# A change to a kernel

A Trainium2 kernel in raw Bass. Each change is traced through the code before it is run; then its result is given, and at the end why.

## The inputs

The reference program's inputs, by name, type and shape:

~~~text
x: float32 [32, 128, 2048]
itok_B_1_7: int32 [32]
itok_B_1_14: int32 [32]
L0_cond_weight: float32 [2048, 2048]
L0_cond_bias: float32 [2048]
L0_cond_lora_a_weights: float32 [8, 16, 2048]
L0_cond_lora_b_weights: float32 [8, 2048, 16]
L0_cond_scaling_factors: float32 [8]
L1_cond_weight: float32 [16, 2048, 2048]
~~~

## The kernel

This version passes the check below. Parts that the changes do not touch are left out, as marked.

~~~python
from contextlib import ExitStack
import concourse.bass as bass
from concourse import mybir
F32 = mybir.dt.float32
F32R = mybir.dt.float32r
I32 = mybir.dt.int32
ALU = mybir.AluOpType
P = 128
NB = 32
T = 16
HT = 8
G = 4
NG = 4
NQ = 8
NA = 8
RANK = 16
NW = 16
C1 = 4
PART = (1, 0, 3, 2)
NU = 8
K = 7
LORA_K = (2, 3, 5, 6)
LATE_K = (2, 5, 6)
NRAW = 8
# ... lines 25 to 47 stand in the diff
                if k in LATE_K:
# ... lines 49 to 56 stand in the diff
                for u in range(NU):
                    for j in range(3):
                        blocks.append(("S", g, h, kc, u, j))
                        if held:
# ... lines 61 to 67 stand in the diff
        g, k, o = index
        if g and k in (1, 4, 5, 6):
            return [("scratch", k, o)]
        return [[("w0", o, 0)],
                [("w0", o, 0), ("w0", o + HT, 0), ("w0", o + HT, 1)],
                [("w0", o, 1)],
                [("w0", o + HT, 1)],
# ... lines 75 to 97 stand in the diff
        return [("w1",) + index]
    return []
def saved(kind, index):
    return (kind == "W" and index[0] == 0 and index[1] in (1, 4, 5, 6)) or (kind == "X" and index[1] == 1)
def pool_steps(kind, index):
    if kind == "W":
        g, k, o = index
        steps = []
        if g == 0:
            steps = {1: ["sub"], 4: ["sub"], 5: ["sub"], 6: ["add"]}.get(k, [])
        if k in (0, 3) or (g == 0 and k in (4, 6)):
# ... lines 109 to 122 stand in the diff
    for b in blocks:
        ts.append(now)
# ... lines 125 to 131 stand in the diff
        if b[0] == "S" and slots[n - 1][0] != "S":
            last[NWS:] = [at[bs_done[i], b[1], LORA_K[2 + i], HT - 1] for i in range(2)]
        count = 0 if n and (b[0] == "S") != (slots[n - 1][0] == "S") else count
        slot_of[b] = count % (NS if b[0] == "S" else NWS)
        prior_of[b] = last[slot_of[b]]
        last[slot_of[b]] = at[b[:5] + (2,)] if b[0] == "S" and b[5] == 1 else at[b]
        count += 1
    def half_of(g, k):
        return (g + k) % 2
    def unit_of(g, s):
# ... lines 142 to 148 stand in the diff
    def y_done(g, h, u):
        if h == 1:
            return at["S", g, 0, C1 - 1, u, 2]
        return at["W", g, 6 if u >= 4 else 5, HT - 1]
    splits = []
    for n, b in enumerate(slots):
        free = te[prior_of[b]] if prior_of[b] is not None else -100.0
        key = max(free + 0.2, ts[at[b]] - LEAD[b[0]])
        splits.append(((-100.0, -38.5)[n] if n < 2 else key, ts[at[b]], b[0], b[1:]))
# ... lines 158 to 164 stand in the diff
                    splits += [(-42.0 + b, need, "XH", (0, b)), (-38.0 + b, need, "XH", (1, b))]
                    continue
                key = free + 0.3 + (need - free) * (b + 0.2) / 4.6
                splits.append((key, need, "X", (g, k, b)))
        for h in range(2):
            for u in range(NU):
                free, need = te[y_done(g, h, u)], ts[at["S", g, h, 0, u, 0]]
                if h == 1:
                    key = free + 3.0
                elif u < 4:
                    key = free + 4.0 + 9.0 * u
                else:
                    key = free + 1.5 + 3.0 * (u - 4)
                splits.append((key, need, "Y", (g, h, u)))
        for i, k in enumerate(LORA_K):
            for q in range(2):
# ... lines 181 to 214 stand in the diff
    dadd_no = {number["W", 0, 1, o]: o + 1 for o in range(HT)}
    def tile_done(g, k, o, part=0):
        return at["LB" if k in (2, 5) or (k == 6 and part) else "W", g, k, o]
    evictions = sorted((te[tile_done(g, k, o, part)], part, (g, k, o, part)) for g in range(NG) for k in range(1, K)
                       for o in range(HT) for part in range(2 if k in (4, 6) else 1))
    ev_no = {what: i + 1 for i, (_, _, what) in enumerate(evictions)}
    def out_no(g, h, kc, b):
        return ((g * 2 + h) * C1 + kc) * G + b
    with ExitStack() as ctx:
        def sb(name, shape, dt=F32):
            return ctx.enter_context(nc.sbuf_tensor(name, shape, dt))
        def sem(name):
            return ctx.enter_context(nc.semaphore(name))
        ops = sb("ops", [P, 2 * HT, 2, 512], F32R)
        cb = sb("cb", [P, 4, HT, 512])
        ws = sb("ws", [P, NS, 2, 1024], F32R)
        raw = sb("raw", [P, NRAW, 1024])
        lows = sb("lows", [P, G * P], F32R)
        ost = sb("ost", [P, NOST, 512])
        eye_s = sb("eye_s", [P, P])
        bias_s = sb("bias_s", [P, T])
# ... lines 236 to 244 stand in the diff
        ids_f = first[0:NB, 384:384 + IDS]
        row_f, index_row = ids_f[:, 0:NB + 1], ids_f[:, NB + 1:2 * NB + 2]
        index_col, id14_col = ids_f[:, 2 * NB + 1:2 * NB + 2], ids_f[:, NB:NB + 1]
        id7_col = ids_f[:, 2 * NB + 2:2 * NB + 3]
# ... lines 249 to 251 left out
        base, pair, key = (first[0:NB, c:c + NB + 1] for c in (704, 740, 776))
        below, put, ones = (first[0:NB, c:c + NB] for c in (812, 844, 876))
        rank, odd_i = first[0:NB, 908:909], first[0:NB, 912:912 + NB + 1].bitcast(I32)
        bank = [ctx.enter_context(nc.psum_tensor(f"acc{i}", [P, 512], F32)) for i in range(8)]
        acca = bank[7]
        s_const = sem("s_const")
        s_eye = sem("s_eye")
        s_ids = sem("s_ids")
        s_ones = sem("s_ones")
        s_key = sem("s_key")
        s_count = sem("s_count")
        s_put = sem("s_put")
        s_order = sem("s_order")
# ... lines 265 to 270 stand in the diff
        s_hi = sem("s_hi")
        s_lo = sem("s_lo")
        s_mm = sem("s_mm")
        s_ev0 = sem("s_ev0")
        s_v = sem("s_v")
        s_low = sem("s_low")
        s_ev1 = sem("s_ev1")
        s_out = [sem(f"s_out{i}") for i in range(NOST)]
# ... lines 279 to 290 stand in the diff
            if b[0] in ("W", "LB"):
# ... lines 292 to 297 stand in the diff
        for n, (key_, _, kind, index) in enumerate(splits):
            scalar_tasks.append((key_, n, "hi", index))
# ... lines 300 to 309 stand in the diff
                    for part in range(2 if k in (4, 6) else 1):
                        vector_tasks.append((te[tile_done(g, k, o, part)] + 0.5, part, "ev0", (g, k, o, part)))
            for h in range(2):
                for kc in range(C1):
# ... lines 314 to 318 left out
        scalar_tasks.sort(key=lambda t: t[:2])
        vector_tasks.sort(key=lambda t: t[:2])
        stores.sort()
        def load_order(eng, what, q, first=0, last=G):
            top = (NB, NW, NA, 2)[what]
            lo, hi = (G * q + first, G * q + last) if what < 3 else (q, q + 1)
            _, values = nc.values_load_multi_w_load_instructions(
                order_i[0:1, what, lo:hi], engines=[eng.engine], min_val=0, max_val=top - 1)
            return values
        def load_flags(eng, what, top):
            _, values = nc.values_load_multi_w_load_instructions(
                order_i[0:1, what, 0:NQ], engines=[eng.engine], min_val=0, max_val=top)
# ... lines 331 to 338 stand in the diff
            registers = {}
            def order(q, what):
                if (what, q) not in registers:
                    registers.pop((what, q - 4 if what == 0 else q - 2), None)
                    registers[what, q] = load_order(eng, what, q)
                return registers[what, q]
            eng.dma_start(ids_i, ids).then_inc(s_ids, 16)
            eng.dma_start(eye_s[:], eye).then_inc(s_eye, 16)
            def store(i, where):
                g, h, kc, b = where
                batch = order(2 * g + h, 0)[b]
                eng.wait_ge(s_ev1, i + 1)
                eng.dma_start(out[bass.ds(batch, 1), :, PART[kc] * 512:PART[kc] * 512 + 512].rearrange("a p n -> (a p) n"),
                              ost[:, i % NOST, :]).then_inc(s_out[i % NOST], 16)
            def save(n):
                kind, index = splits[n][2:4]
                r, _ = saves[n]
                if n in dadd_no:
                    eng.wait_ge(s_dadd, dadd_no[n])
                else:
                    eng.wait_ge(s_pool, pool_no[n, len(pool_steps(kind, index)) - 1])
                dst = w0_sums[sum_of[index[1]], index[2]] if kind == "W" else x_sums[index[0], index[2]]
                eng.dma_start(dst, raw[:, place[r], :]).then_inc(s_save[place[r]], 16)
            stored, waiting, ordered, batches = 0, [], False, []
            for r in range(len(place)):
                n, i, what = split_of[r]
                while waiting and raws[waiting[0]][-1][0] + SAVE_AFTER <= r:
                    save(waiting.pop(0))
                if prior[r] is not None:
                    m, j, _ = split_of[prior[r]]
                    while stored < len(stores) and stores[stored][0] <= splits[m][0]:
# ... lines 370 to 377 stand in the diff
                        else:
                            eng.wait_ge(s_pool, pool_no[m, j])
                    else:
                        eng.wait_ge(s_lo, m + 1)
                        if m in saves:
                            eng.wait_ge(s_save[place[r]], saves[m][1])
# ... lines 384 to 393 stand in the diff
                        eng.dma_start(raw[:, second, :], w0[1, 0]).then_inc(s_raw[second], 16)
                elif what[0] == "scratch":
# ... lines 396 to 419 stand in the diff
                    for b in range(2):
                        src = bt[bass.ds(order(2 * g + h, 2)[2 * q + b], 1), :, oh * 1024:(oh + 1) * 1024]
                        eng.dma_start(dst[RANK * b:RANK * (b + 1)], src.rearrange("a r n -> (a r) n"))\
                            .then_inc(done, 16)
                else:
                    _, g, h, kc, u, j = what
                    q = 2 * g + h
# ... lines 427 to 445 stand in the diff
                steps = pool_steps(kind, index)
                if kind == "X" and index == (0, 1, 0):
                    eng.wait_ge(s_lo, x_split(0, 0) + 1)
# ... lines 449 to 454 stand in the diff
                                r = raws[n][i + j][0]
                                eng.wait_ge(s_raw[place[r]], landed[r])
                        if i:
                            eng.wait_ge(s_pool, pool_no[n, i - 1])
                        a, b = raw_tile(n, i), raw_tile(n, i + 1)
                        eng.tensor_tensor(b, b, a, ALU.subtract if step == "sub" else ALU.add).then_inc(s_pool, 1)
# ... lines 461 to 463 left out
                    if i:
                        eng.wait_ge(s_pool, pool_no[n, i - 1])
                    else:
                        eng.wait_ge(s_raw[place[r]], landed[r])
# ... lines 468 to 475 stand in the diff
                            v = t[:, 512 * s2 + P * (c + s2):512 * s2 + P * (c + s2) + P]
# ... lines 477 to 490 stand in the diff
                v, hi, lo = cube(g, h, u), ops[:, k:k + 2, 0, :], ops[:, k:k + 2, 1, :]
# ... lines 492 to 512 stand in the diff
            return [(v, hi)], [(v, hi, lo)]
# ... lines 514 to 520 stand in the diff
                load_first(eng, 0, 2 + b, batches[b])
            for _, n, what, index in scalar_tasks:
                if what == "ev1":
                    g, h, kc, b = index
                    if n >= NOST:
                        eng.wait_ge(s_out[n % NOST], 16 * (n // NOST))
                    eng.wait_ge(s_mm, at["S", g, h, kc, NU - 1, max(0, b - 1)] + 1)
                    eng.copy(ost[:, n % NOST, :], l1_bank(h, kc, b)[:]).then_inc(s_ev1, 1)
                    continue
                if what == "ev0":
# ... lines 531 to 536 stand in the diff
                kind = splits[n][2]
                if n in dadd_no:
                    eng.wait_ge(s_dadd, dadd_no[n])
                elif pool_steps(kind, index):
                    eng.wait_ge(s_pool, pool_no[n, len(pool_steps(kind, index)) - 1])
                elif raws[n]:
# ... lines 543 to 550 stand in the diff
                elif kind == "X":
                    m = half_done(*index[:2])
                    if m is not None:
                        eng.wait_ge(s_mm, m + 1)
                elif kind == "Y":
                    g, h, u = index
                    eng.wait_ge(s_mm, y_done(g, h, u) + 1)
# ... lines 558 to 566 left out
                for src, hi in split_views(n)[0]:
                    ins = eng.copy(hi, src)
                ins.then_inc(s_hi, 1)
        @block.vector
        def _(eng):
# ... lines 572 to 594 left out
            eng.tensor_scalar(put, places, rank[:, 0:1], None, ALU.is_equal).then_inc(s_key, 1)
            eng.tensor_copy(wide, id7_col.to_broadcast([NB, P])).then_inc(s_key, 1)
            eng.wait_ge(s_put, 1)
            eng.tensor_copy(order_i[:, 0:2, :].rearrange("p k b -> p (k b)"), acca[0:1, 128:128 + 2 * NB])\
                .then_inc(s_order, 1)
            eng.wait_ge(s_put, 2)
            eng.tensor_copy(sorted_f[:], bank[6][:, 0:NB]).then_inc(s_order, 1)
            eng.wait_ge(s_order, 2)
            eng.tensor_copy(order_i[:, 2, :], sorted_f[0:1]).then_inc(s_order, 1)
            quads = order_i[:, 1, :].rearrange("p (q b) -> p q b", b=G)
            eng.tensor_tensor(order_i[:, 3, 0:NQ], quads[:, :, 2], quads[:, :, 3], ALU.not_equal)\
                .then_inc(s_order, 1)
# ... lines 607 to 623 stand in the diff
                    r = raws[n][2][0]
                    eng.wait_ge(s_raw[place[r]], landed[r])
                    a, b = raw_tile(n, 1), raw_tile(n, 2)
                    eng.tensor_tensor(b, b, a, ALU.add).then_inc(s_dadd, 1)
                    continue
                if what == "low":
                    g, i = n // 2, n % 2
# ... lines 631 to 651 stand in the diff
                    g, k, o, part = index
                    acc = bank_of(("W", g, k, o))[:]
                    c11, c21, c12, c22 = (cb[:, i, o, :] for i in range(4))
                    lo_bias, hi_bias = bias_s[:, o:o + 1], bias_s[:, HT + o:HT + o + 1]
                    if k in (1, 2):
                        eng.wait_ge(s_v, g * HT + o + 1)
                    if g and (k, part) in ((1, 0), (3, 0), (4, 0)):
                        h, u = {1: (1, 0), 3: (0, 4), 4: (1, 4)}[k]
                        eng.wait_ge(s_lo, number["Y", g - 1, h, u + o // 2] + 1)
# ... lines 661 to 667 left out
                    if k == 1:
                        ins = eng.tensor_tensor(c12, acc, c11, ALU.add)
                    elif k == 2:
                        ins = eng.scalar_tensor_tensor(out=c11, in0=acc, scalar=lo_bias, in1=c11,
                                                       op0=ALU.add, op1=ALU.add)
                    elif k == 3:
                        ins = eng.scalar_tensor_tensor(out=c21, in0=acc, scalar=hi_bias, in1=c12,
# ... lines 675 to 690 left out
                for src, hi, lo in split_views(n)[1]:
                    ins = eng.tensor_tensor(lo, src, hi, ALU.subtract)
                ins.then_inc(s_lo, 1)
        @block.tensor
        def _(eng):
            eng.wait_ge(s_ones, 2)
            eng.wait_ge(s_key, 2)
            for side in range(2):
                c = (NB + 1) * side
                eng.matmul(acca[0:NB, c:c + NB], ones, near[:, side, :], start=True, stop=True)
                ins = eng.matmul(acca[0:NB, c + NB:c + NB + 1], near[:, side, :], ones[:, 0:1], start=True, stop=True)
            ins.then_inc(s_count, 1)
            eng.wait_ge(s_key, 10)
            eng.matmul(acca[0:1, 128:128 + NB], index_col, put, start=True, stop=True)
            eng.matmul(acca[0:1, 128 + NB:128 + 2 * NB], id14_col, put, start=True, stop=True).then_inc(s_put, 1)
            eng.wait_ge(s_key, 11)
            eng.matmul(bank[6][:, 0:NB], wide, put, start=True, stop=True).then_inc(s_put, 1)
            eng.wait_ge(s_hi, 1)
            for i in range(WARM):
                eng.matmul(bank[0][:], ws[:, 0, 0, 0:P], ws[:, 0, 0, 0:512], start=True, stop=True)
            for blk in blocks:
                if blk == ("W", 0, 0, 2):
                    eng.wait_ge(s_order, 4)
# ... lines 714 to 733 stand in the diff
                    n, h, acc = slot_of[blk], HT * half_of(g, k), bank_of(blk)[:]
                    if o == 0 and k not in (2, 5):
                        eng.wait_ge(s_lo, x_split(g, k, 0) + 1)
                    eng.wait_ge(s_lo, number[blk] + 1)
                    if k == 6:
                        if o >= 4:
                            eng.wait_ge(s_ev0, ev_no[g, 6, o - 4, 1])
                        elif g:
                            eng.wait_ge(s_ev1, out_no(g - 1, 1, 3, o) + 1)
                    elif k == 0 and o < 3:
                        if g:
                            eng.wait_ge(s_ev1, out_no(g - 1, 1, 2, o) + 1)
# ... lines 746 to 751 left out
                    for t in range(HT):
                        wh, wl = ws[:, n, 0, P * t:P * t + P], ws[:, n, 1, P * t:P * t + P]
                        xh, xl = ops[:, h + t, 0, :], ops[:, h + t, 1, :]
                        if g == k == o == 0 and t == 4:
                            eng.wait_ge(s_lo, x_split(g, k) + 1)
                        eng.matmul(acc, wh, xh, start=(t == 0), stop=False)
                        eng.matmul(acc, wh, xl, start=False, stop=False)
                        if t == HT - 1 and k == 3:
                            i = LORA_K.index(k)
                            if o == 0:
# ... lines 762 to 768 stand in the diff
                elif blk[0] == "LB":
                    _, g, k, o = blk
                    acc, i = bank_of(blk)[:], LORA_K.index(k)
                    if o == 0:
                        eng.wait_ge(s_lo, max(number["BS", g, i, q] for q in range(2)) + 1)
                        eng.wait_ge(s_low, 4 * g + 2 * (i // 2) + 2)
                    if k == 6:
# ... lines 776 to 782 stand in the diff
                    _, g, h, kc, u, j = blk
                    c = h * C1 + kc
                    if u == 0:
                        for b in ((0, 1), (2,), (3,))[j]:
                            if c >= 2:
                                eng.wait_ge(s_ev1, out_no(g, (c - 2) // C1, (c - 2) % C1, b) + 1)
# ... lines 789 to 792 left out
                            else:
                                eng.wait_ge(s_low, 4 * g + 4)
# ... lines 795 to 798 left out
                    for s2 in range(2):
# ... lines 800 to 805 left out
                        for b in ((0, 1), (2,), (3,))[j]:
                            acc = l1_bank(h, kc, b)[:]
                            yh, yl = (ops[:, unit, w, P * b:P * b + P] for w in range(2))
                            begin, end = u == 0 and s2 == 0, u == NU - 1 and s2 == 1
                            eng.matmul(acc, yh, wh, start=begin, stop=False)
                            eng.matmul(acc, yh, wl, start=False, stop=False)
                            ins = eng.matmul(acc, yl, wh, start=False, stop=end)
                    ins.then_inc(s_mm, 1)
def kernel(x, itok_B_1_7, itok_B_1_14, L0_cond_weight, L0_cond_bias, L0_cond_lora_a_weights,
# ... lines 815 to 817 left out
    from concourse.bass_utils import run_bass_kernel_spmd as run
    c = np.ascontiguousarray
    x = np.asarray(x)
# ... lines 821 to 830 stand in the diff
        "bt": c(np.asarray(L0_cond_lora_b_weights).transpose(0, 2, 1)),
        "bias": c(np.asarray(L0_cond_bias).reshape(T, P).T),
# ... lines 833 to 840 stand in the diff
    aps = {name: nc.dram_tensor(name, a.shape, mybir.dt.from_np(a.dtype), kind="ExternalInput").ap()
           for name, a in arrays.items()}
    o = nc.dram_tensor("out", (NB, P, T * P), F32, kind="ExternalOutput").ap()
# ... lines 844 to 846 left out
~~~

## The check

Each version is built for the chip and then run in the instruction-level simulator with its race detector on. The run must end, and the outputs must be finite and agree with the reference within bounds. A version can fail by a data race, a semaphore race, a deadlock, NaN or inf, wrong values, a read of memory that it has not written, or a refusal by the build. The simulator fills memory that was never written with NaN and refuses most reads of bytes that still belong to an earlier tile.

## Change 1, to the kernel above

~~~diff
--- before.py
+++ after.py
@@ -25,23 +25,26 @@
 NWS = 4
 NS = 6
 NOST = 4
-LB0 = 3
+LA_AT = 6
 IDS = 5 * NB + 3
 STEP = 2048.0
 WARM = 9
+CONST_AT = 14
 MM = 0.2267
-LEAD = {"W": 8.0, "LA": 8.0, "S": 13.0}
+LEAD = {"W": 8.0, "S": 13.0}
 SAVE_AFTER = 5
 def plan_blocks():
     blocks = []
     held = []
     for g in range(NG):
         for k in range(K):
-            if k in (2, 5):
-                blocks.append(("LA", g, 1 if k == 2 else 3))
+            if k == 2:
+                blocks += [("LA", g, 1), ("LA", g, 3)]
             late = []
             for o in range(HT):
                 blocks.append(("W", g, k, o))
+                if (k, o) == (0, LA_AT):
+                    blocks += [("LA", g, 0), ("LA", g, 2)]
                 if held:
                     blocks += held
                     held = []
@@ -49,8 +52,6 @@
                     late.append(("LB", g, k, o))
                     if o:
                         blocks.append(late.pop(0))
-            if k in (0, 4):
-                blocks.append(("LA", g, 0 if k == 0 else 2))
             held += late
         for h in range(2):
             for kc in range(C1):
@@ -61,7 +62,7 @@
                             blocks += held
                             held = []
     return blocks
-COST = {"W": 24 * MM, "LA": 16 * MM, "LB": 0.24}
+COST = {"W": 24 * MM, "LA": 2.1, "LB": 0.24}
 LORA_COST = 0.24
 def raws_of(kind, index):
     if kind == "W":
@@ -75,23 +76,16 @@
                 [("w0", o + HT, 0), ("w0", o, 0)],
                 [("scratch", 1, o), ("w0", o, 1)],
                 [("w0", o + HT, 0), ("w0", o + HT, 1)]][k]
-    if kind == "XH":
-        return [("x", 0, 0, index[1], 0)] if index[0] == 0 else []
     if kind == "X":
         g, k, b = index
-        b11, b21, b12, b22 = (("x", g, h, b, i) for h in range(2) for i in range(2))
-        return [[b11],
-                [b12, b22, b11],
-                [b21],
-                [("t2", g, b), b21],
+        b11, _, b12, b22 = (("x", g, h, b, i) for h in range(2) for i in range(2))
+        return [[],
+                [b22],
+                [],
+                [("t2", g, b)],
                 [b12, b22],
                 [b22],
                 [b11, b12]][k]
-    if kind == "LA":
-        g, i = index
-        if i == 3:
-            return [("a0", g, 1, 0), ("a0", g, 1, 1)]
-        return [("a0", g, i // 2, i % 2)]
     if kind == "BS":
         return [("bt",) + index]
     if kind == "S":
@@ -109,14 +103,12 @@
             steps = steps + ["eye"]
         return steps
     if kind == "X":
-        return {1: ["sub", "add"], 3: ["sub"], 4: ["sub"], 6: ["sub"]}.get(index[1], [])
-    if kind == "LA":
-        return {2: ["neg"], 3: ["add"]}.get(index[1], [])
+        return {1: ["minus", "plus"], 3: ["less"], 4: ["sub"], 6: ["sub"]}.get(index[1], [])
     if kind == "S":
         g, h, kc, u, j = index
         return ["eye2"] if u // 2 == PART[kc] else []
     return []
-def program(nc, xt, a0, w0, w1, bt, bias, ids, half, scal, eye, out):
+def program(nc, xt, a0, w0, w1, bt, bias, ids, scal, eye, out):
     blocks = plan_blocks()
     at = {b: n for n, b in enumerate(blocks)}
     ts, te, now = [], [], 0.0
@@ -125,7 +117,7 @@
         now += COST[b[0]] if b[0] != "S" else (12 if b[5] == 0 else 6) * MM
         now += LORA_COST if b[0] == "W" and b[2] == 3 else 0.0
         te.append(now)
-    slots = [b for b in blocks if b[0] in ("W", "LA", "S")]
+    slots = [b for b in blocks if b[0] in ("W", "S")]
     bs_done = ["LB", "LB"]
     slot_of, prior_of, last, count = {}, {}, [None] * NS, 0
     for n, b in enumerate(slots):
@@ -142,7 +134,7 @@
         return (HT * ((g + 1) % 2) if s < HT else HT * (g % 2)) + s % HT
     def half_done(g, k):
         if k >= 2:
-            return at["LA", g, (k - 2) // 2] if k in (2, 6) else at["W", g, k - 2, HT - 1]
+            return at["W", g, k - 2, HT - 1]
         if g == 0:
             return None
         return at["S", g - 1, 1, C1 - 1, 3 if k == 0 else NU - 1, 2]
@@ -158,7 +150,7 @@
     for g in range(NG):
         for k in range(K):
             n = half_done(g, k)
-            need = ts[at["LA", g, 1 if k == 2 else 3] if k in (2, 5) else at["W", g, k, 0]]
+            need = ts[at["LA", g, 1] if k == 2 else at["W", g, k, 0]]
             free = te[n] if n is not None else -42.0 + 45.0 * k
             for b in range(G):
                 if g == k == 0:
@@ -181,34 +173,56 @@
                 need = ts[at["W", g, k, 0]]
                 splits.append((need - 16.0 + q, need, "BS", (g, i, q)))
     splits.sort()
+    splits_key = {(kind, *index): key for key, _, kind, index in splits}
     number = {(kind, *index): n for n, (_, _, kind, index) in enumerate(splits)}
     def x_split(g, k, part=1):
         if g == k == 0:
             return max(number["XH", part, b] for b in range(G))
         return max(number["X", g, k, b] for b in range(G))
-    place, prior, landed, raws = [], [], [], {}
+    place, prior, landed, raws, ring = [], [], [], {}, 0
     owner = [None] * NRAW
     fills = [0] * NRAW
     saves, save_count = {}, [0] * NRAW
     pool_no, pool_total = {}, 0
-    for n, (_, _, kind, index) in enumerate(splits):
+    extra = [(-41.0, ("first",))]
+    for g in range(NG):
+        la_key = 14.0
+        if g:
+            la_key = te[at["S", g - 1, 1, C1 - 1, NU - 1, 2]] + 8.0
+            begin = ts[at["S", g - 1, 1, 0, 0, 0]]
+            extra += [(begin + 20.0 + 8.0 * b + 32.0 * n, ("x", g, i, b, 0)) for n, i in enumerate((1, 3, 2))
+                      for b in range(G)]
+        else:
+            extra += [(splits_key["X", 0, i % 2 + 1, b] - 0.1, ("x", 0, i, b, 0)) for i in (2, 3) for b in range(G)]
+        extra.append((la_key, ("la", g, 0)))
+        extra.append((te[at["LA", g, 2]] + 0.6, ("la", g, 1)))
+        extra += [(te[at["W", g, 1, 2]] + 4.0 * b, ("x", g, 1, b, 1)) for b in range(G)]
+    extra.sort()
+    split_of = {}
+    for n, (key_, _, kind, index) in enumerate(splits):
+        while extra and extra[0][0] <= key_:
+            split_of[len(place)] = (-1, 0, extra.pop(0)[1])
+            place.append(None)
+            prior.append(None)
+            landed.append(0)
         raws[n] = []
         for what in raws_of(kind, index):
             r = len(place)
-            k = r % NRAW
+            k = ring % NRAW
+            ring += 1
             place.append(k)
             prior.append(owner[k])
-            fills[k] += 16 * {"a0": G, "bt": 2}.get(what[0], 1)
+            fills[k] += 16 * (2 if what[0] == "bt" else 1)
             landed.append(fills[k])
             raws[n].append((r, what))
             owner[k] = r
         if saved(kind, index):
-            save_count[raws[n][-1][0] % NRAW] += 16
-            saves[n] = (raws[n][-1][0], save_count[raws[n][-1][0] % NRAW])
+            k = place[raws[n][-1][0]]
+            save_count[k] += 16
+            saves[n] = (raws[n][-1][0], save_count[k])
         for step, what in enumerate(pool_steps(kind, index)):
             pool_total += 1
             pool_no[n, step] = pool_total
-    split_of = {}
     for n in raws:
         for i, (r, what) in enumerate(raws[n]):
             split_of[r] = (n, i, what)
@@ -236,9 +250,8 @@
         sorted_f = sb("sorted_f", [P, NB])
         order_i = sb("order_i", [1, 4, NB], I32)
         mask = sb("mask", [P, NB])
-        part_s = sb("part_s", [P, NB])
-        half_s = sb("half_s", [P, NB])
-        scal_s = sb("scal_s", [P, NA])
+        tiny = sb("tiny", [NB, 2])
+        scal_s = sb("scal_s", [P, 2 * NA])
         first = cb[:, 3].rearrange("p o n -> p (o n)")
         wide = first[0:NB, 0:P]
         ids_i = first[0:NB, 128:128 + IDS].bitcast(I32)
@@ -265,6 +278,8 @@
         s_mask = sem("s_mask")
         s_first = [sem(f"s_first{b}") for b in range(G)]
         s_raw = [sem(f"s_raw{i}") for i in range(NRAW)]
+        s_x = [[sem(f"s_x{i}_{b}") for b in range(G)] for i in range(1, 4)]
+        s_la = [sem(f"s_la{j}") for j in range(2)]
         s_save = [sem(f"s_save{i}") for i in range(NRAW)]
         s_pool = sem("s_pool")
         s_dadd = sem("s_dadd")
@@ -279,12 +294,19 @@
         w0_sums = nc.dram_tensor("w0_sums", (4, HT, P, 1024), F32).ap()
         x_sums = nc.dram_tensor("x_sums", (NG, G, P, 1024), F32).ap()
         sum_of = {1: 0, 4: 1, 5: 2, 6: 3}
+        def la(j, b, t):
+            c = 256 * (b % 2) + 32 * t
+            return ost[:, 2 * j + b // 2, c:c + 32]
+        def xt_tile(i, b):
+            return cb[:, i, 2 * b:2 * b + 2, :].rearrange("p t n -> p (t n)")
+        def x_ready(eng, i, b, fill):
+            eng.wait_ge(s_x[i - 1][b], 16 * fill)
         def raw_tile(n, i):
             kind, index = splits[n][2:4]
             t = raw[:, place[raws[n][i][0]], :]
             if kind == "BS":
                 return t[0:2 * RANK]
-            return t[:, 0:512] if kind == "LA" else t
+            return t
         def cube(g, h, u):
             return cb[:, 2 * h + u // 4, 2 * u % HT:2 * u % HT + 2, :]
         def bank_of(b):
@@ -292,6 +314,8 @@
                 _, g, k, o = b
                 return bank[o % 4] if k == 6 else bank[4 + (HT * k + o) % 3]
             return None
+        def acca_of(h, b):
+            return (bank[3] if h else acca)[32 * b:32 * b + 32, P * b:P * b + P]
         def l1_bank(h, kc, b):
             return bank[(0 if (h * C1 + kc) % 2 else 4) + b]
         scalar_tasks, vector_tasks, stores = [], [], []
@@ -300,10 +324,10 @@
             vector_tasks.append((key_ + 1.2, n, "lo", index))
             if n in dadd_no:
                 vector_tasks.append((key_ - 0.5, n, "dadd", index))
-        vector_tasks.append((50.0, 0, "mask", None))
+        vector_tasks.append((26.0, 0, "mask", None))
         for g in range(NG):
-            for i in range(2):
-                vector_tasks.append((te[at["LA", g, 2 * i + 1]] + 0.2, 2 * g + i, "low", None))
+            vector_tasks.append((te[at["LA", g, 1]] + 0.2, 2 * g, "low", None))
+            vector_tasks.append((te[at["W", g, 3, HT - 1]] + 0.2, 2 * g + 1, "low", None))
             for o in range(HT):
                 scalar_tasks.append((te[at["W", g, 0, o]] + 0.5, g * HT + o, "ev0", (g, 0, o, 0)))
                 for k in range(1, K):
@@ -331,8 +355,8 @@
             return values
         def load_first(eng, part, b, batch):
             src = xt[bass.ds(batch, 1), 0].rearrange("a p n -> (a p) n")
-            k, cols = place[raws[number["XH", 0, b]][0][0]], slice(512 * part, 512 * part + 512)
-            eng.dma_start(raw[:, k, cols], src[:, cols]).then_inc(s_first[b] if part else s_raw[k], 16)
+            cols = slice(512 * part, 512 * part + 512)
+            eng.dma_start(xt_tile(1, b)[:, cols], src[:, cols]).then_inc(s_first[b] if part else s_x[0][b], 16)
         block = ctx.enter_context(nc.Block())
         @block.sync
         def _(eng):
@@ -370,8 +394,6 @@
                         store(*stores[stored][1:])
                         stored += 1
                     kind, index = splits[m][2:4]
-                    if kind == "XH":
-                        m = number["XH", 1, index[1]]
                     if j + 1 < len(raws[m]):
                         if m in dadd_no and j == 1:
                             eng.wait_ge(s_dadd, dadd_no[m])
@@ -384,10 +406,50 @@
                 if what[0] not in ("w0", "scratch", "t2") and not ordered:
                     ordered = True
                     eng.wait_ge(s_order, 1)
+                if what[0] == "first":
+                    for b in range(2):
+                        batches.append(load_order(eng, 0, 0, b, b + 1)[0])
+                        load_first(eng, 0, b, batches[b])
+                    registers[0, 0] = batches + list(load_order(eng, 0, 0, 2, 4))
+                    eng.wait_ge(s_x[0][0], 16)
+                    for b in range(G):
+                        load_first(eng, 1, b, registers[0, 0][b])
+                    continue
+                if what[0] == "la":
+                    _, g, j = what
+                    if j:
+                        eng.wait_ge(s_mm, at["LA", g, 2] + 1)
+                    elif g:
+                        while stored < g * len(stores) // NG:
+                            store(*stores[stored][1:])
+                            stored += 1
+                        for i in range(NOST):
+                            eng.wait_ge(s_out[i], 16 * (g * NB * C1 // NOST // NG))
+                    else:
+                        eng.wait_ge(s_order, 4)
+                    for h in range(2):
+                        for b in range(G):
+                            src = a0[bass.ds(order(2 * g + h, 2)[b], 1), b % 2, j].rearrange("a p n -> (a p) n")
+                            cols = slice(256 * (b % 2), 256 * (b % 2) + 256)
+                            eng.dma_start(ost[:, 2 * h + b // 2, cols], src).then_inc(s_la[h], 16)
+                    continue
+                if n < 0:
+                    _, g, i, b, again = what
+                    if again:
+                        eng.wait_ge(s_pool, pool_no[number["X", g, 1, b], 1])
+                        eng.wait_ge(s_mm, at["LA", g, 0] + 1)
+                    elif g:
+                        eng.wait_ge(s_lo, number["Y", g - 1, i // 2, 4 * (i % 2) + b] + 1)
+                    elif i == 3:
+                        eng.wait_ge(s_order, 4)
+                    h, ih = (1, 1) if again else {1: (0, 0), 2: (1, 0), 3: (0, 1)}[i]
+                    src = xt[bass.ds(order(2 * g + h, 0)[b], 1), ih].rearrange("a p n -> (a p) n")
+                    eng.dma_start(xt_tile(i, b), src).then_inc(s_x[i - 1][b], 16)
+                    continue
                 dst, done = raw[:, place[r], :], s_raw[place[r]]
                 if what[0] == "w0" and n == number["W", 0, 0, 1]:
                     continue
-                elif what[0] == "w0":
+                if what[0] == "w0":
                     eng.dma_start(dst, w0[what[1], what[2]]).then_inc(done, 16)
                     if n == 0:
                         second = place[raws[number["W", 0, 0, 1]][0][0]]
@@ -396,24 +458,10 @@
                     eng.dma_start(dst, w0_sums[sum_of[what[1]], what[2]]).then_inc(done, 16)
                 elif what[0] == "t2":
                     eng.dma_start(dst, x_sums[what[1], what[2]]).then_inc(done, 16)
-                elif what[0] == "x" and splits[n][2] == "XH":
-                    if what[3] == 1:
-                        for b in range(2):
-                            batches.append(load_order(eng, 0, 0, b, b + 1)[0])
-                            load_first(eng, 0, b, batches[b])
-                        registers[0, 0] = batches + list(load_order(eng, 0, 0, 2, 4))
-                        eng.wait_ge(s_raw[place[raws[number["XH", 0, 0]][0][0]]], 16)
-                        for b in range(G):
-                            load_first(eng, 1, b, registers[0, 0][b])
                 elif what[0] == "x":
                     _, g, h, b, ih = what
                     src = xt[bass.ds(order(2 * g + h, 0)[b], 1), ih].rearrange("a p n -> (a p) n")
                     eng.dma_start(dst, src).then_inc(done, 16)
-                elif what[0] == "a0":
-                    _, g, h, ih = what
-                    for b in range(G):
-                        src = a0[bass.ds(order(2 * g + h, 2)[b], 1), ih].rearrange("a p n -> (a p) n")
-                        eng.dma_start(dst[:, P * b:P * b + P], src).then_inc(done, 16)
                 elif what[0] == "bt":
                     _, g, k, q = what
                     h, oh = k // 2, k % 2
@@ -427,19 +475,18 @@
                     src = w1[bass.ds(order(q, 1)[j + (j > 0)], 1), PART[kc], u].rearrange("a p n -> (a p) n")
                     cond = {"cond": order(q, 3)[0], "cond_hint": False} if j == 2 else {}
                     eng.dma_start(dst, src, **cond).then_inc(done, 16)
-                if r == 14:
-                    eng.dma_start(half_s[:], half).then_inc(s_const, 16)
+                if n in saves and i + 1 == len(raws[n]):
+                    waiting.append(n)
+                if r == CONST_AT:
                     eng.dma_start(scal_s[:], scal).then_inc(s_const, 16)
                     eng.dma_start(bias_s[:], bias).then_inc(s_const, 16)
-                if n in saves and i + 1 == len(raws[n]):
-                    waiting.append(n)
             for i in range(stored, len(stores)):
                 store(*stores[i][1:])
             for k in range(NOST):
                 eng.wait_ge(s_out[k], 16 * (NB * C1 // NOST))
         @block.gpsimd
         def _(eng):
-            eng.memset(mask[0:NB, 0:1], 0.0).then_inc(s_ones, 1)
+            eng.memset(tiny[:, 0:1], 0.0).then_inc(s_ones, 1)
             eng.memset(ones, 1.0).then_inc(s_ones, 1)
             eng.wait_ge(s_eye, 16)
             for n, (_, _, kind, index) in enumerate(splits):
@@ -449,6 +496,23 @@
                 elif kind == "X" and index[1] == 1 and index[2] == 0:
                     eng.wait_ge(s_mm, at["S", index[0] - 1, 1, C1 - 1, NU - 1, 2] + 1)
                 for i, step in enumerate(steps):
+                    if step in ("minus", "plus", "less"):
+                        g, _, b = index
+                        t, c = raw_tile(n, 0), {"plus": 1, "minus": 2, "less": 3}[step]
+                        if i:
+                            eng.wait_ge(s_pool, pool_no[n, i - 1])
+                        else:
+                            r = raws[n][0][0]
+                            eng.wait_ge(s_raw[place[r]], landed[r])
+                        if step == "plus" and not g:
+                            eng.wait_ge(s_first[b], 16)
+                        x_ready(eng, c, b, 2 * g + 1 if c == 1 else g + 1)
+                        x = xt_tile(c, b)
+                        if step == "less":
+                            eng.tensor_tensor(t, x, t, ALU.subtract).then_inc(s_pool, 1)
+                        else:
+                            eng.tensor_tensor(t, t, x, ALU.add if c == 1 else ALU.subtract).then_inc(s_pool, 1)
+                        continue
                     if step in ("sub", "add"):
                         for j in range(2):
                             if not (i and j == 0):
@@ -468,8 +532,6 @@
                     if step == "eye":
                         v = t[:, P * index[2]:P * index[2] + P]
                         eng.tensor_tensor(v, v, eye_s[:], ALU.add).then_inc(s_pool, 1)
-                    elif step == "neg":
-                        eng.tensor_scalar(t, t, -1.0, None, ALU.mult).then_inc(s_pool, 1)
                     else:
                         c = 2 * index[3] % 4
                         for s2 in range(2):
@@ -477,14 +539,12 @@
                             ins = eng.tensor_tensor(v, v, eye_s[:], ALU.add)
                         ins.then_inc(s_pool, 1)
         bs = ws[:, NWS:NS]
-        def a_view(n):
-            return ws[:, n, 0, :].rearrange("p (t n) -> p t n", t=HT)
         def split_views(n):
             kind, index = splits[n][2:4]
             if kind == "BS":
                 g, i, q = index
                 src, dst = raw_tile(n, 0), bs[:, i % 2, q, :]
-                return [(src, dst[r:r + 32]) for r in (32, 96, 0)], [(src, dst[0:32], dst[64:96])]
+                return [(src, dst[r:r + 32]) for r in (32, 0)], [(src, dst[0:32], dst[64:96])]
             if kind == "Y":
                 g, h, u = index
                 k = unit_of(g, 2 * u)
@@ -492,21 +552,17 @@
                 return [(v, hi)], [(v, hi, lo)]
             if kind == "XH":
                 part, b = index
-                t = raw_tile(number["XH", 0, b], 0)[:, 512 * part:512 * part + 512]
+                t = xt_tile(1, b)[:, 512 * part:512 * part + 512]
                 i = 4 * part
                 v = t.rearrange("p (t n) -> p t n", t=4)
                 hi, lo = (ops[:, i:i + 4, w, P * b:P * b + P] for w in range(2))
                 return [(v, hi)], [(v, hi, lo)]
-            t = raw_tile(n, len(raws[n]) - 1)
+            t = raw_tile(n, len(raws[n]) - 1) if raws[n] else xt_tile(index[1] + 1, index[2])
             if kind == "X":
                 g, k, b = index
                 i = HT * half_of(g, k)
                 v = t.rearrange("p (t n) -> p t n", t=HT)
                 hi, lo = (ops[:, i:i + HT, w, P * b:P * b + P] for w in range(2))
-            elif kind == "LA":
-                v = t.rearrange("p (b t r) -> p t b r", t=HT, r=RANK)
-                dst = a_view(slot_of[(kind,) + index]).rearrange("p t (b r) -> p t b r", r=RANK)
-                hi, lo = dst[:, :, 0:G], dst[:, :, G:2 * G]
             else:
                 k = slot_of[(kind,) + index]
                 v, hi, lo = t, ws[:, k, 0, :], ws[:, k, 1, :]
@@ -514,7 +570,7 @@
         @block.scalar
         def _(eng):
             eng.wait_ge(s_ones, 1)
-            eng.copy(part_s[0:NB, 0:1], mask[0:NB, 0:1])
+            eng.copy(tiny[:, 1:2], tiny[:, 0:1])
             eng.wait_ge(s_order, 1)
             batches = load_order(eng, 0, 0, 2, 4)
             for b in range(2):
@@ -531,6 +587,8 @@
                     g, k, o, _ = index
                     if g:
                         eng.wait_ge(s_lo, number["Y", g - 1, 0, o // 2] + 1)
+                    elif o == HT - 1:
+                        eng.wait_ge(s_mask, 3)
                     eng.wait_ge(s_mm, at["W", g, k, o] + 1)
                     eng.copy(cb[:, 0, o, :], bank_of(("W", g, k, o))[:]).then_inc(s_v, 1)
                     continue
@@ -543,8 +601,11 @@
                     r = raws[n][-1][0]
                     eng.wait_ge(s_raw[place[r]], landed[r])
                 elif kind == "XH":
-                    eng.wait_ge(s_first[index[1]], 16)
-                if kind in ("W", "LA", "S"):
+                    eng.wait_ge(s_first[index[1]] if index[0] else s_x[0][index[1]], 16)
+                elif kind == "X":
+                    g, k, b = index
+                    x_ready(eng, k + 1, b, 2 * g + 1 if k == 0 else g + 1)
+                if kind in ("W", "S"):
                     m = prior_of[(kind,) + index]
                     if m is not None:
                         eng.wait_ge(s_mm, m + 1)
@@ -607,17 +668,17 @@
             idsb_f = sorted_f[:]
             for _, n, what, index in vector_tasks:
                 if what == "mask":
-                    eng.wait_ge(s_const, 48)
-                    eng.tensor_scalar(mask[:], idsb_f, 0.0, scal_s[:, 0:1], ALU.is_equal, ALU.mult)\
+                    eng.wait_ge(s_const, 32)
+                    pick = cb[:, 0, HT - 1, 0:NB * NA].rearrange("p (b a) -> p b a", a=NA)
+                    eng.tensor_tensor(pick, idsb_f.unsqueeze(2).to_broadcast([P, NB, NA]),
+                                      scal_s[:, NA:2 * NA].unsqueeze(1).to_broadcast([P, NB, NA]), ALU.is_equal)\
                         .then_inc(s_mask, 1)
-                    for a in range(1, NA):
-                        eng.tensor_scalar(part_s[:], idsb_f, float(a), scal_s[:, a:a + 1], ALU.is_equal,
-                                          ALU.mult).then_inc(s_mask, 1)
-                        eng.wait_ge(s_mask, 2 * a)
-                        eng.tensor_tensor(mask[:], mask[:], part_s[:], ALU.add).then_inc(s_mask, 1)
-                        eng.wait_ge(s_mask, 2 * a + 1)
-                    eng.tensor_tensor(mask[:], mask[:], half_s[:], ALU.mult).then_inc(s_mask, 1)
-                    eng.wait_ge(s_mask, 2 * NA)
+                    eng.wait_ge(s_mask, 1)
+                    eng.tensor_tensor(pick, pick, scal_s[:, 0:NA].unsqueeze(1).to_broadcast([P, NB, NA]), ALU.mult)\
+                        .then_inc(s_mask, 1)
+                    eng.wait_ge(s_mask, 2)
+                    eng.tensor_reduce(mask[:], pick, mybir.AxisListType.X, ALU.add).then_inc(s_mask, 1)
+                    eng.wait_ge(s_mask, 3)
                     continue
                 if what == "dadd":
                     eng.wait_ge(s_pool, pool_no[n, 0])
@@ -631,21 +692,18 @@
                     eng.wait_ge(s_mm, at["LA", g, 2 * i + 1] + 1)
                     if n:
                         eng.wait_ge(s_mm, at["W", g, 3, HT - 1] + 1 if i else at["LB", g - 1, 6, HT - 1] + 1)
-                    for q in range(2):
-                        b, to_ = G * n + 2 * q, 2 * P * q
-                        for src_row, to in ((32 * q, 0), (32 * q, 64), (64 + 32 * q, 96)):
-                            m = mask[src_row:src_row + 32, b:b + 2].unsqueeze(2).to_broadcast([32, 2, P])
-                            acc = acca[src_row:src_row + 32, to_:to_ + 2 * P].rearrange("p (b t) -> p b t", b=2)
-                            dst = lows[to:to + 32, to_:to_ + 2 * P].rearrange("p (b t) -> p b t", b=2)
-                            ins = eng.tensor_tensor(dst, acc, m, ALU.mult)
+                    for b in range(G):
+                        rows, cols = slice(32 * b, 32 * b + 32), slice(P * b, P * b + P)
+                        for to in (0, 64):
+                            ins = eng.tensor_scalar(lows[to:to + 32, cols], acca_of(i, b),
+                                                    mask[rows, G * n + b:G * n + b + 1], None, ALU.mult)
                     ins.then_inc(s_low, 1)
                     eng.wait_ge(s_low, 2 * n + 1)
                     for b in range(G):
-                        src_row, cols = 32 * (b // 2), slice(P * b, P * b + P)
+                        rows, cols = slice(32 * b, 32 * b + 32), slice(P * b, P * b + P)
                         ins = eng.scalar_tensor_tensor(
-                            out=lows[32:64, cols], in0=acca[src_row:src_row + 32, cols],
-                            scalar=mask[src_row:src_row + 32, G * n + b:G * n + b + 1], in1=lows[0:32, cols],
-                            op0=ALU.mult, op1=ALU.subtract)
+                            out=lows[32:64, cols], in0=acca_of(i, b), scalar=mask[rows, G * n + b:G * n + b + 1],
+                            in1=lows[0:32, cols], op0=ALU.mult, op1=ALU.subtract)
                     ins.then_inc(s_low, 1)
                     continue
                 if what == "ev0":
@@ -714,20 +772,22 @@
                     differ = load_flags(eng, 3, 1)
                 if blk[0] == "LA":
                     _, g, i = blk
-                    k = (0, 2, 4, 5)[i]
-                    n, h = slot_of[blk], HT * half_of(g, k)
-                    eng.wait_ge(s_lo, number[blk] + 1)
-                    if i % 2:
-                        eng.wait_ge(s_lo, x_split(g, k) + 1)
-                    elif i == 0 and g:
+                    h, ih = i // 2, i % 2
+                    for b in range(G):
+                        if g == i == 0:
+                            eng.wait_ge(s_first[b], 16)
+                        c, fill = ((1, 2 * g + 1), (3, g + 1), (2, g + 1), (1, 2 * g + 2))[i]
+                        x_ready(eng, c, b, fill)
+                    eng.wait_ge(s_la[h], 16 * G * (2 * g + ih + 1))
+                    if i == 0 and g:
                         eng.wait_ge(s_ev1, out_no(g - 1, 1, 2, 3) + 1)
-                    elif i == 2:
-                        eng.wait_ge(s_low, 4 * g + 2)
+                    elif i == 2 and g:
+                        eng.wait_ge(s_ev1, out_no(g - 1, 1, 3, 3) + 1)
                     for t in range(HT):
-                        for w in range(2):
-                            ins = eng.matmul(acca[:], a_view(n)[:, t, :], ops[:, h + t, w, :],
-                                             start=(i % 2 == 0 and t == 0 and w == 0),
-                                             stop=(i % 2 == 1 and t == HT - 1 and w == 1))
+                        for b in range(G):
+                            ins = eng.matmul(acca_of(h, b), la(h, b, t), xt_tile(c, b)[:, P * t:P * t + P],
+                                             start=(ih == 0 and t == 0), stop=(ih == 1 and t == HT - 1),
+                                             tile_position=(0, 32 * b))
                     ins.then_inc(s_mm, 1)
                 elif blk[0] == "W":
                     _, g, k, o = blk
@@ -762,7 +822,7 @@
                                 eng.wait_ge(s_lo, max(number["BS", g, i, q] for q in range(2)) + 1)
                             for q in range(2):
                                 cols = slice(2 * P * q, 2 * P * q + 2 * P)
-                                eng.matmul(acc[:, cols], bs[:, i % 2, q, P * o:P * o + P], lows[:, cols],
+                                eng.matmul(acc[:, cols], bs[0:96, i % 2, q, P * o:P * o + P], lows[0:96, cols],
                                            start=False, stop=False)
                         ins = eng.matmul(acc, wl, xh, start=False, stop=(t == HT - 1))
                     ins.then_inc(s_mm, 1)
@@ -776,7 +836,7 @@
                         eng.wait_ge(s_ev0, ev_no[g, 6, o, 0])
                     for q in range(2):
                         cols = slice(2 * P * q, 2 * P * q + 2 * P)
-                        ins = eng.matmul(acc[:, cols], bs[:, i % 2, q, P * o:P * o + P], lows[:, cols],
+                        ins = eng.matmul(acc[:, cols], bs[0:96, i % 2, q, P * o:P * o + P], lows[0:96, cols],
                                          start=False, stop=True, skip_group_check=True)
                     ins.then_inc(s_mm, 1)
                 else:
@@ -821,10 +881,13 @@
     at = np.arange(NB)
     quad, lane, id14 = at // G, at % G, np.asarray(itok_B_1_14)
     places = np.where(lane < 2, 2 * quad + lane, NB // 2 + 2 * quad + lane - 2)
+    a_t = np.asarray(L0_cond_lora_a_weights).reshape(NA, RANK, 2, HT, P).transpose(0, 2, 4, 3, 1)
+    a0 = np.zeros((NA, 2, 2, P, HT, 2 * RANK), np.float32)
+    a0[:, 0, :, :, :, :RANK] = a_t
+    a0[:, 1, :, :, :, RANK:] = a_t
     arrays = {
         "xt": c(x.reshape(NB, P, 2, HT, P).transpose(0, 2, 4, 3, 1)).reshape(NB, 2, P, HT * P),
-        "a0": c(np.asarray(L0_cond_lora_a_weights).reshape(NA, RANK, 2, HT, P).transpose(0, 2, 4, 3, 1))
-        .reshape(NA, 2, P, HT * RANK),
+        "a0": a0.reshape(NA, 2, 2, P, HT * 2 * RANK),
         "w0": c(np.asarray(L0_cond_weight).reshape(T, P, 2, HT, P).transpose(0, 2, 4, 3, 1)).reshape(T, 2, P, HT * P),
         "w1": c(np.asarray(L1_cond_weight).reshape(NW, C1, 512, NU, 2, P).transpose(0, 1, 3, 5, 4, 2))
         .reshape(NW, C1, NU, P, 1024),
@@ -833,8 +896,8 @@
         "ids": c(np.hstack([np.tile(id14, (NB, 1)), id14[:, None], np.tile(at, (NB, 1)), at[:, None],
                             np.asarray(itok_B_1_7)[:, None], at[:, None] < at, STEP * (at[:, None] > at),
                             np.tile(places, (NB, 1))]).astype(np.int32)),
-        "half": c((np.arange(P)[:, None] % 32 // RANK == np.arange(NB)[None, :] % 2).astype(np.float32)),
-        "scal": c(np.broadcast_to(np.asarray(L0_cond_scaling_factors).reshape(1, NA), (P, NA))),
+        "scal": c(np.broadcast_to(np.concatenate([np.asarray(L0_cond_scaling_factors), np.arange(NA)])
+                                  .astype(np.float32), (P, 2 * NA))),
         "eye": np.eye(P, dtype=np.float32),
     }
     nc = bacc.Bacc("TRN2", target_bir_lowering=False, num_devices=1, dynamic_dma_scratch_size=1024)
~~~

### Trace

1. Diff in order.
 - Plan: LA blocks move. LA0 and LA2 follow `("W", g, 0, 6)`; LA1 and LA3 open k=2. LA leaves `slots` and `splits`.
 - X raws shrink, with new pool steps `minus`, `plus`, `less`. `half_done` drops LA.
 - `extra` entries (`first`, `la`, `x`) enter the sync stream; raw slots use `ring`.
 - `part_s` and `half_s` go; `tiny` and a wider `scal_s` come. Semaphores `s_x` and `s_la` are new.
 - xt tiles live in `cb[:, 1..3]`, A tiles in `ost`.
 - LA accumulates in bank 7 (h=0) and bank 3 (h=1), one quadrant per b.
 - Mask is built in `cb[:, 0, 7]`. BS uses 96 rows. Host `a0` is padded to 32 columns; constants change.

2. Does `r == CONST_AT` land on an entry that `continue`s, so the constants never load? Keys: W000 at -100 gives r0, `first` r1, W001 r2, W002 (2.88) r3, x2b0 (5.14) r4, X010 (5.24) r5, W003 (8.32) r6, W004 (13.76) r7, `la` (14.0) r8, x2b1 r9, X011 (14.97) r10, W005 (19.2) r11, x2b2 (24.59) r12, W006 (24.645) r13, X012 (24.69) r14. r14 is a raw fill, so both DMAs issue, giving `s_const` 32, which is what the mask waits for. W001 skips with `continue` at r2, not 14. Closed.

3. Are the X values the same? `b12` is tile 2 and `b22` is raw: `minus` gives b22-b12, then `plus` with tile 1 adds b11, as the old sub/add did. `less` gives b21 - t2, as before. For k=0 and k=2, `xt_tile(index[1] + 1, ...)` gives tile 1 (b11) and tile 3 (b21). The saved slot is now b22's own raw slot and `save` waits on the last pool step, so t2 holds the sum.

4. Fill counts of `s_x`. Tile 1 gets two fills per g: 2g+1 and 2g+2. For g=0 the first half adds 16 to `s_x[0][b]` and the second half adds 16 to `s_first[b]`; LA0 and `plus` also wait `s_first`. For g=3 the waits are 112 and 128. Tiles 2 and 3 get g+1. Could a later fill satisfy an earlier wait? The again fill waits for `plus` and LA(g,0), and PE reached LA(g,0) only after W(g,0,0) waited for X(g,0) lo. All three kinds of reader of tile 1 are therefore finished.

5. Who overwrites the cb tiles? `xt_tile(i, b)` is `cb[:, i, 2b:2b+2]`, and `cube` for (h=i//2, u=4(i%2)+b) is the same bytes. The g≥1 DMA waits exactly that Y's `s_lo`. Tile 2 is overwritten by `c12` at k=1: that eviction follows W(g,1,o), after LA(g,2) in PE order and after X(g,1) lo. Tile 1 goes at k=3, after LA(g,3). Tile 3: the guard list puts its first eviction at k=4, after X(g,3) `less`; the lines writing c22 are left out. For g=0, tile 3 also holds the `first` scratch, and its DMA waits `s_order` 4, after both PE products were copied out. Nothing is open here.

6. `ost` shared with A tiles. `la` j=0 loads 4 DMAs per h, +64 on `s_la[h]`; PE waits 64(2g+ih+1), so 64, 128, up to 512. j=1 waits LA(g,2), and LA(g,0) is earlier in the queue; the Trainium skill's TensorE page says matmuls complete in program order. For g=1, sync first issues 32 stores and waits each `s_out[i]` at 16*(128//4//4)=128, which is 8 stores a slot. ev1 of the same g waits an S matmul, later than LA(g,3). Overwrites are ordered both ways.

7. Could sync sit in those stores for ever? It needs the last ev1 of g-1, whose S blocks use raws with keys below `la_key` = te+8. Sync has issued them. The ev1 key itself is in left-out lines, though a normal one sits near te. LA(1,0) is about 38 time units later and no S(g-1) waits on it. The `la` j=1 wait needs LA(g,2), with W(g,0,0..6) and tiles 1 and 2 issued at earlier keys. No cycle is visible.

8. Banks. For h=0, bank 7: last L1 user is c=6, b=3 (even, 4+3), and LA0 waits `out_no(g-1,1,2,3)`. For h=1, bank 3: c=7, and LA2 waits `out_no(g-1,1,3,3)`. Between LA0 and LA1, W uses banks 4..6, so the bits survive. W(g,6,3) writes bank 3, but LB(g,5,0) earlier in the queue waits `s_low` 4g+4, so `low` has finished reading. The four b starts hit four distinct quadrants; the Trainium skill's PSUM page says `first_mm` clears bank × written quadrants. LA(0,0) follows the PE wait for `s_order` 4, so the routing results in acca are already taken.

9. LoRA arithmetic. `a0[id, b%2, j]` puts 16 ranks in the lower or upper half and zeros in the rest, replacing `half`. `lows` rows 0:32 and 64:96 hold hi, 32:64 hold the remainder; BS rows 0:64 hold hi and 64:96 the lo, giving three products over 96 rows. No row 96..127 is read. The old h=1 form, (-a0)(b22-b12)+(a0+a1)b22, equals a0·b12+a1·b22, which LA2 and LA3 now sum. Partition starts 0..96 are multiples of 32, and `tile_position=(0, 32*b)` matches an output start of 32b.

10. Mask: three vector operations, each separated by a wait 1, 2, 3. `pick` occupies 256 floats of `cb[:, 0, 7]`, and the scalar eviction for o=7 at g=0 waits `s_mask` 3. `scal_s` columns 8..15 hold 0..7 against the sorted ids. `tiny` is memset before its copy through `s_ones`. The argument order of `tensor_reduce` and the builder's acceptance of fp32 column tiles cannot be checked from the printed lines.

11. Ring and saves: `ring` counts only raw fills, while SAVE_AFTER counts r with extras, so each save is issued no later than 5 raw fills on, before reuse at 8. t2 reads follow the slot's reuse, whose `s_save` wait orders the DRAM write. `half_done` now names W(g,k-2,7), the last reader of that ops half, because LA reads none. Closed.

12. Forecast: no fault follows from the printed lines. The riskiest new access is the second fill of `xt_tile(1, b)`, closed by `eng.wait_ge(s_mm, at["LA", g, 0] + 1)` with the `plus` wait. The residual risk is a builder rule on the column-tiled fp32 matmuls, or an unseen key.

Verdict before the run: it passes the check (chance of passing: 77 in 100).

### Result

The version passed the check. It also gave the right result on a Trainium2 chip.

## Why change 1 passed

A near version failed with a data race:

~~~text
RaceCondition: Single-core race (core 0)
READ(order_i) without proper synchronization with prior op WRITE(order_i) which is DVE instruction #14, but this READ is only synchronized with DVE instructions through #12.
Prior Instruction I-15057 : DVE TensorCopy wait:S[s_order]>=2 out=[dt.int32@order_i_set+64:[[128, 1], [1, 32]]] in=[dt.float32@sorted_f_set:[[32, 1], [1, 32]]]  update:S[s_order]++1
Current Instruction I-185 :  SP TensorLoad out=[R[SP_tmp_load_order_i_181], R[SP_tmp_load_order_i_182], R[SP_tmp_load_order_i_183], R[SP_tmp_load_order_i_184]] in=[dt.int32@order_i_set+64:[[128, 1], [1, 4]]] 
Prior Instruction Traceback:
  File 
~~~

From that version to this one:

~~~diff
--- before.py
+++ after.py
@@ -316,6 +316,5 @@
             return None
         def acca_of(h, b):
-            c = P * ((b + h) % G)
-            return acca[32 * b:32 * b + 32, c:c + P]
+            return (bank[3] if h else acca)[32 * b:32 * b + 32, P * b:P * b + P]
         def l1_bank(h, kc, b):
             return bank[(0 if (h * C1 + kc) % 2 else 4) + b]
@@ -427,4 +426,6 @@
                         for i in range(NOST):
                             eng.wait_ge(s_out[i], 16 * (g * NB * C1 // NOST // NG))
+                    else:
+                        eng.wait_ge(s_order, 4)
                     for h in range(2):
                         for b in range(G):
@@ -781,4 +782,6 @@
                     if i == 0 and g:
                         eng.wait_ge(s_ev1, out_no(g - 1, 1, 2, 3) + 1)
+                    elif i == 2 and g:
+                        eng.wait_ge(s_ev1, out_no(g - 1, 1, 3, 3) + 1)
                     for t in range(HT):
                         for b in range(G):
~~~

The new early reader of `order_i` is the easiest place to break. At g=0 the `("la", 0, 0)` entry, key 14.0, calls `order(2 * g + h, 2)`, an SP register load from row 2. The general guard before it is only `eng.wait_ge(s_order, 1)`, which covers rows 0 and 1. Row 2 is written by `eng.tensor_copy(order_i[:, 2, :], sorted_f[0:1])`, whose completion is the third increment. `else: eng.wait_ge(s_order, 4)` comes before the loads and covers it.

The near version lacks that `else`. Its message names this pair: DVE TensorCopy #14 writing `order_i_set+64` (row 2 of 32 columns) and SP TensorLoad I-185 reading it, synchronized only through #12. The rule, that a cross-engine read needs a wait covering the write, comes from the message and the Trainium skill's account of independent engines.

The near diff also moves h=1 out of bank 7. There, LA2's start would clear quadrant bits while LA0's sum awaited LA1, whose `start=False` matmul would overwrite it, by the Trainium skill's PSUM page. That consequence was not run. `bank[3]` avoids it, and `out_no(g - 1, 1, 3, 3)` orders its reuse.

The trace in hindsight. The forecast was right. The r14 placement, the 32 stores with wait 128, the 112 and 128 tile waits and the bank 7 and bank 3 users all recount correctly.

The bank and quadrant reasoning of step 8 and the buffer lifetimes of steps 4 to 6 carried most of the verdict. Step 6 counted `s_la` but never asked who writes the row of `order_i` that addresses those DMAs, so the line the near version lacks was not examined. Step 5 cited `s_order` 4 only for tile 3.

Step 5's c22 write and step 7's ev1 key rested on left-out lines. The pass settles step 10's doubts about `tensor_reduce` and the column tiles.

To carry over. When a DMA that takes its address from a computed index table moves earlier in a queue, check that its wait covers the write of the exact row it loads, not just the table's first row.
